# A change to a kernel

A Trainium2 kernel in raw Bass. Each change is traced through the code before it is run; then its result is given, and at the end why.

## The inputs

From the reference program:

~~~python
kernel_name = 'mk_conv_preact_d2_conv_nchw256_r2_2fc7af'
~~~

The reference program's inputs, by name, type and shape:

~~~text
x: float32 [4, 128, 48, 48]
L0_conv_w_offset: float32 [27, 128, 3, 3]
L0_conv_b_offset: float32 [27]
L0_conv_w_conv: float32 [128, 128, 3, 3]
L0_conv_b_conv: float32 [128]
L0_conv_gamma: float32 [128]
L0_conv_beta: float32 [128]
L1_conv_weight: float32 [128, 128, 3, 3]
L1_conv_bias: float32 [128]
~~~

## The kernel

This version passes the check below. Parts that the changes do not touch are left out, as marked.

~~~python
import concourse.bass as bass
from concourse import mybir
from contextlib import ExitStack
F32 = mybir.dt.float32
I32 = mybir.dt.int32
ALU = mybir.AluOpType
ACT = mybir.ActivationFunctionType
P = 128
B, H, W = 4, 48, 48
HW = H * W
TAPS = 9
PW = W + 2
TILES = 3
CP = TILES * P
ROWS = CP // W
CHUNKS = HW // CP
ALL = B * CHUNKS
GROUP = 4
EPS = 1e-5
SIDE = H + 1
TABLE = SIDE * SIDE
ROUND = 12582912.0
NEWTON = 3
RSTEPS = 4 + 2 * NEWTON
STEPS = 6
BY_TILE = (0, ALL - 1)
TAP_SETS = ((0, 1, 2), (3, 4, 5), (6, 7, 8))
LAST_SETS = ((0, 1, 2), (3, 4, 5), (6, 7), (8,))
TILE_ROWS = 3
LEAD = 4
SUMS, TURNS = 5, 3
IMAGES = 2
def copy_lag(c):
    return 1 if c in BY_TILE else 2
def conv_lag(c):
    return 1 if c in BY_TILE else 2
SPREAD = {4: (0,), 5: (1,), 6: (2, 3), 7: (4, 5), 8: (6, 7)}
FIRST_SPREAD = {5: (0, 1), 6: (2, 3), 7: (4, 5), 8: (6, 7)}
LAST_TAPS = (8,)
def offset_taps(c, i):
    if c == 0 and i < 3:
        return 1, tuple(range(3 * i, 3 * i + 3))
    if i == 0 and c + 1 < ALL:
        return c + 1, LAST_TAPS
    spread = SPREAD if c else FIRST_SPREAD
    if c + 2 < ALL and i in spread:
        return c + 2, spread[i]
    return None, ()
SHIFT_SUMS = (2, 3, 4)
FIRST_TURN, FIRST_INDEX, FIRST_V_TURN, FIRST_V_COPY = 3, 4, 7, 8
OM_TURN, MASKS, OUT_COPY, V_TURN, V_COPY = 1, 3, 5, 6, 7
INDEX_SLOTS = {(2, 1): 1, (2, 2): 2, (2, 3): 3, (3, 0): 4, (3, 1): 5, (3, 2): 6, (3, 3): 7}
IDX_SLOT, WT_SLOT = (3, 0), (3, 3)
def items(c):
    if c not in BY_TILE:
        return [[(k, t) for t in range(TILES)] for k in range(TAPS)]
    return [[(k, t) for k in taps] for t in range(TILES) for taps in (LAST_SETS if (c, t) == (ALL - 1, TILES - 1) else TAP_SETS)]
def first_item(c):
    return sum(len(items(i)) for i in range(c))
def all_items():
    return [(c, i) for c in range(ALL) for i in range(len(items(c)))]
LAST_SUMS = len(all_items()) - 3
def last_use(c, unit):
    return next(i for i, units in enumerate(items(c)) if unit in units)
def item(c, i):
    return first_item(c) + i
def sums_at(c, i, slot=3):
    return 4 * item(c, i) + slot + 1
def turns_at(c, i):
    return item(c, i) + 1
def copies_at(c, i):
    return item(c, i) - copy_lag(c) + 1
def ready_sums(c):
    return sums_at(c - 1, *WT_SLOT)
def pos_step(part):
    return part * STEPS + 1
def landed(c, i):
    return 16 * sum(len(items(e)[i]) for e in range(c + 1) if i < len(items(e)))
TILE_ENDS = [(t + 1) * len(TAP_SETS) - 1 for t in range(TILES - 1)] + [len(items(ALL - 1)) - 1]
WARM_ITEMS = (4, 5, 6)
BANDS = 4
BR = H // BANDS
BP = BR * W
HB = BP // 2
HALF = W // 2
INV_EXTRA = (1, 3)
XN_PARTS = 3
X0 = tuple(range(CHUNKS + 1))
BAND_ORDER = (1, 0, 3, 2)
MIX = 4
def build(nc, x_d, tab_d, woff_d, wconv_d, w1_d, boff_d, par_d, grid_d, out_d):
    with ExitStack() as ctx:
        def sb(name, shape, dt=F32):
            return ctx.enter_context(nc.sbuf_tensor(name, shape, dt))
        def ps(name):
            return ctx.enter_context(nc.psum_tensor(name, [P, 512], F32))
        def sem(name):
            return ctx.enter_context(nc.semaphore(name))
        x = sb("x", [P, B * HW])
        o = sb("o", [P, B * HW])
        xn = sb("xn", [P, IMAGES * PW, PW])
        g = sb("g", [P, TAPS, TILES, 4, P])
        mixed = g[:].rearrange("p k t q c -> p (k t q c)")[:, 0:MIX * PW * HALF].rearrange("p (m r w) -> p m r w", m=MIX, w=HALF)
        acc = sb("acc", [P, SUMS, TILES, P])
        cols = sb("cols", [P, TURNS, CP])
        woff = sb("woff", [P, TAPS, 27])
        wconv = sb("wconv", [P, TAPS, P])
        wcs = sb("wcs", [P, 2, TAPS, P])
        w1 = sb("w1", [P, TAPS, P])
        w1_rows = w1[:].rearrange("p (y x) c -> p y x c", x=3)
        w_mix = sb("w_mix", [P, 9, P])
        w_plus, w_minus, w_outer = (w_mix[:, i:i + 3, :] for i in (0, 3, 6))
        boff = sb("boff", [27, 1])
        params = sb("params", [P, 4])
        grid = sb("grid", [P, CHUNKS, TILES, 18])
        ident = sb("ident", [P, P])
        gavg = sb("gavg", [P, P])
        om = sb("om", [27, CP])
        mask = sb("mask", [P, TILES, 9])
        pos = sb("pos", [P, TILES, 18])
        low = sb("low", [P, TILES, 18])
        less_frac = sb("less_frac", [P, TILES, 18])
        share = sb("share", [P, 2, 2, TILES, 9])
        edge = sb("edge", [P, TILES, 18])
# ... lines 125 to 129 left out
        my = sb("my", [P, 2, TILES, 9])
        row = sb("row", [P, TILES, 9])
        idx = sb("idx", [P, 2, TILES, 9], I32)
        wt0 = sb("wt0", [P, 2, TILES, 9])
        bst = sb("bst", [P, 2 * BANDS, 6])
        mv = sb("mv", [P, 2])
        dev = sb("dev", [P, 2])
# ... lines 137 to 146 left out
        OMT = ps("OMT")
        VU = ps("VU")
        TP = (ps("TP0"), ps("TP1"))
        CO = (ps("CO0"), ps("CO1"))
        PA = (ps("PA0"), ps("PA1"))
        first = PA[0][:, 0:CP].rearrange("p (u c) -> p u c", c=P)
        wt = PA[1][:, 0:2 * 4 * TILES * 9].rearrange("p (n q t k) -> p n q t k", n=2, q=4, k=9)
        OM, OT = OMT[0:27, 0:CP], OMT[:, CP:CP + 96]
        VT, UT = VU[0:9, 0:CP], VU[0:9, CP:CP + P]
        MX = ((OMT, VU, *TP), (*CO, *PA))
# ... lines 157 to 190 left out
        bn_terms = sem("bn_terms")
        warm = sem("warm")
        std_ready = sem("std_ready")
        inv_ready = sem("inv_ready")
        bn_ready = sem("bn_ready")
        w_mixed = sem("w_mixed")
        relued = sem("relued")
        added = sem("added")
        summed = sem("summed")
        normed = sem("normed")
        mixed0 = sem("mixed0")
        mixed_ready = sem("mixed_ready")
        conv1 = sem("conv1")
        unmixed = sem("unmixed")
        finished = sem("finished")
        stored = sem("stored")
        block = ctx.enter_context(nc.Block())
        def interior(t, row, rows):
            return t[:, row:row + rows, 1:1 + W]
        def group_stats(n):
            return (VU if n < B else OMT)[:, 500:502]
        def scale_of(n):
            return gscale[:, n:n + 1]
        def shift_of(n):
            return gshift[:, n, 8:9]
        def rows_of(t, start, n):
            return t[:, start:start + n].rearrange("p (r w) -> p r w", w=W)
        def co_bank(c, t):
            return CO[(c + t) % 2] if c == ALL - 1 and c in BY_TILE else CO[c % 2]
        def add_band(eng, b, j):
            s = b * HW + j * BP
            return eng.tensor_tensor(x[:, s:s + BP], x[:, s:s + BP], o[:, s:s + BP], ALU.add)
        def mix(eng, b, h, m):
            first, rows = (0, BR + 2) if h == 0 else (h * BR + 2, BR)
            src = xn[:, b % IMAGES * PW + first:b % IMAGES * PW + first + rows, :]
            d0, d2 = src[:, :, 0:W:2], src[:, :, 2:PW:2]
            d1, d3 = src[:, :, 1:W:2], src[:, :, 3:PW:2]
            p, q, op = ((d0, d2, ALU.subtract), (d1, d2, ALU.add), (d2, d1, ALU.subtract), (d1, d3, ALU.subtract))[m]
            return eng.tensor_tensor(mixed[:, m, first:first + rows, :], p, q, op)
        @block.sync
        def _(sp):
            for i in range(0, CHUNKS, 2):
                sp.dma_start(x[:, X0[i] * CP:X0[i + 1] * CP], x_d[:, 0, X0[i] * CP:X0[i + 1] * CP]).then_inc(x0_in[i], 16)
            sp.dma_start(woff[:], woff_d).then_inc(wo_in, 16)
            sp.dma_start(boff[:], boff_d).then_inc(wo_in, 16)
            sp.dma_start(grid[:], grid_d).then_inc(gr_in, 16)
            sp.dma_start(wconv[:], wconv_d).then_inc(wc_in, 16)
            sp.dma_start(params[:], par_d).then_inc(wc_in, 16)
            for b in range(1, B):
                if b > 1:
                    sp.wait_ge(xr_in[b - 2], 16)
                sp.dma_start(x[:, b * HW:(b + 1) * HW], x_d[:, b]).then_inc(xr_in[b - 1], 16)
            sp.dma_start(w1[:], w1_d).then_inc(w1_in, 16)
            for n in range(B * BANDS):
                sp.wait_ge(finished, 2 * n + 2)
                sp.dma_start(out_d[:, n * BP:(n + 1) * BP], x[:, n * BP:(n + 1) * BP]).then_inc(stored, 16)
            sp.wait_ge(stored, 16 * B * BANDS)
        @block.gpsimd
        def _(pl):
            xn4 = xn[:].rearrange("p (b r) w -> p b r w", b=IMAGES)
            pl.memset(wz[:], 0.0).then_inc(consts, 1)
            pl.memset(eps[:], EPS).then_inc(consts, 1)
            pl.memset(last_stats[:, 0:1], float(B * HW - 2 * P)).then_inc(consts, 1)
            pl.memset(gshift[:], 0.0).then_inc(consts, 1)
            pl.memset(gavg[:], 1.0 / GROUP).then_inc(consts, 1)
            pl.memset(ident[:], 0.0).then_inc(consts, 1)
            gv = gavg[:].rearrange("p (a b) -> p a b", b=GROUP)
            pl.wait_ge(consts, 5)
            pl.affine_select(out=gv, in_=gv, compare_op=ALU.is_ge, fill=0.0, base=0,
                             pattern=[[-GROUP, P // GROUP], [0, GROUP]], channel_multiplier=1).then_inc(consts, 1)
            pl.wait_ge(consts, 7)
            pl.affine_select(out=gv, in_=gv, compare_op=ALU.is_ge, fill=0.0, base=GROUP - 1,
                             pattern=[[GROUP, P // GROUP], [0, GROUP]], channel_multiplier=-1).then_inc(consts, 1)
            pl.affine_select(out=ident[:], in_=ident[:], compare_op=ALU.not_equal, fill=1.0, base=0,
                             pattern=[[-1, P]], channel_multiplier=1).then_inc(consts, 1)
            pl.memset(xn4[:, :, 0:PW:PW - 1, :], 0.0).then_inc(consts, 1)
            pl.memset(xn4[:, :, 1:1 + H, 0:PW:PW - 1], 0.0).then_inc(consts, 1)
            for c in range(ALL):
                if c < 2:
                    pl.wait_ge(idx_ready, 2 * c + 1)
                else:
                    pl.wait_ge(sum_step, sums_at(c - 1, *IDX_SLOT))
                for i, units in enumerate(items(c)):
                    if c == 0 and i == len(TAP_SETS):
                        pl.wait_ge(idx_ready, 2)
                    if c:
                        used = max(last_use(c - 1, unit) for unit in units)
                        if i < len(items(c - 1)):
                            used = max(used, i)
                        if first_item(c - 1) + used > first_item(c) + i - LEAD:
                            pl.wait_ge(sum_step, (first_item(c - 1) + used + 1) * 4)
                    if first_item(c) + i >= LEAD:
                        pl.wait_ge(turned, first_item(c) + i - LEAD + 1)
                    for k, t in units:
                        pl.indirect_dma_start(
                            out=g[:, k, t].rearrange("p q c -> p (q c)"), out_offset=None, in_=tab_d,
                            in_offset=bass.IndirectOffsetOnAxis(ap=idx[:, c % 2, t, k:k + 1], axis=0),
                        ).then_inc(gathered[i], 16)
            def add(b):
                for j in range(0, BANDS, 2):
                    pl.wait_ge(relued, b * BANDS + (BAND_ORDER.index(j) + 1))
                    add_band(pl, b, j).then_inc(added, 1)
            def mix_band(b, h):
                pl.wait_ge(normed, b * BANDS + (h + 1))
                if b:
                    pl.wait_ge(conv1, MIX * ((b - 1) * BANDS + min(h + 2, BANDS)))
                for m in range(MIX):
                    mix(pl, b, h, m).then_inc(mixed_ready, 1)
            add(0)
            for b in range(B - 1):
                mix_band(b, 1)
                mix_band(b, 2)
                add(b + 1)
                mix_band(b, 3)
                mix_band(b + 1, 0)
            for h in range(1, BANDS):
                mix_band(B - 1, h)
        @block.tensor
        def _(pe):
            def group_mean(n):
                pe.wait_ge(group_terms, 2 * n + 1)
                nc.tensor.matmul(group_stats(n)[:, 0:1], gavg[:], mv[:, 0:1], start=True, stop=True).then_inc(group_sums, 1)
            def group_var(n):
                pe.wait_ge(group_terms, 2 * n + 2)
                nc.tensor.matmul(group_stats(n)[:, 1:2], gavg[:], dev[:, 1:2], start=True, stop=True).then_inc(group_sums, 1)
            def shift_sums(b, taps=range(TAPS)):
                if taps[0] == 0:
                    pe.wait_ge(gn_ready, b + 1)
                for k in taps:
                    last = nc.tensor.matmul(UT, gshift[:, b, 8 - k:17 - k], wconv[:, k, :], start=(k == 0), stop=(k == TAPS - 1))
                if taps[-1] == TAPS - 1:
                    last.then_inc(u_summed, 1)
            def warm_up(n, bank=PA[0]):
                for _ in range(n):
                    nc.tensor.matmul(bank[:, 0:P], gavg[:], gavg[:], start=True, stop=True)
            def offset_conv(c, taps=range(TAPS), first=0, rows=ROWS):
                row = c // CHUNKS % IMAGES * PW + c % CHUNKS * ROWS + first
                for k in taps:
                    last = nc.tensor.matmul(OM[:, first * W:(first + rows) * W], woff[:, k, :],
                                            xn[:, row + k // 3:row + k // 3 + rows, k % 3:k % 3 + W],
                                            start=(k == 0), stop=(k == TAPS - 1))
                if taps[-1] == TAPS - 1 and c < 2:
                    last.then_inc(om_ready, 1)
            def turn_offsets(tiles=range(TILES)):
                for t in tiles:
                    last = nc.tensor.transpose(OT[:, 32 * t:32 * t + 27], om[:, t * P:(t + 1) * P], ident[0:27, 0:27])
                return last
            def turn_first_offsets(part, tiles=range(TILES)):
                pe.wait_ge(om_copied, part + 1)
                turn_offsets(tiles).then_inc(om_turned, 1)
            def turn_v(c):
                if c < 2:
                    pe.wait_ge(v_ready, c + 1)
                else:
                    pe.wait_ge(sum_step, sums_at(c - 1, V_TURN, 0))
                for t in range(TILES):
                    last = nc.tensor.transpose(VT[:, t * P:(t + 1) * P], vsum[:, t, :], ident[:])
                if c == 0:
                    last.then_inc(v_turned, 1)
            def conv_shift(c, t, lo, hi):
                if c == ALL - 1 and t == 2:
# ... lines 352 to 362 left out
            def conv_item(c, i):
# ... lines 364 to 375 left out
                if c == ALL - 1 and i in TILE_ENDS:
                    last.then_inc(conved, 1)
            def turn_item(c, i):
                units = items(c)[i]
                s = first_item(c) + i
                pe.wait_ge(sum_step, (s + 1) * 4)
                if c in BY_TILE and s > 1:
                    pe.wait_ge(copied, s - 1)
                for n in range(len(units)):
                    last = nc.tensor.transpose(TP[s % 2][:, n * P:(n + 1) * P], acc[:, s % SUMS, n, :], ident[:])
                last.then_inc(turned, 1)
            pe.wait_ge(consts, 8)
            warm_up(14)
# ... lines 389 to 444 left out
                        i = SHIFT_SUMS.index(k) * (TAPS // len(SHIFT_SUMS))
                        shift_sums(b, range(i, i + TAPS // len(SHIFT_SUMS)))
            for item in order[convs:]:
                conv_item(*item)
            warm_up(12)
            pe.wait_ge(relued, 1)
            warm_up(10)
            pe.wait_ge(relued, BANDS)
            warm_up(11)
            def layer1_band(n, h, stats=None):
                if n > 1:
                    pe.wait_ge(finished, 2 * (n - 1))
                for m in range(MIX):
                    if n == 0:
                        pe.wait_ge(mixed0, m + 1)
                    else:
                        pe.wait_ge(mixed_ready, MIX * (n - 1) + m + 1)
                    for ky in range(3):
                        w = (w1_rows[:, ky, 0], w_plus[:, ky], w_minus[:, ky], w1_rows[:, ky, 2])[m]
                        r = h * BR + ky
                        last = nc.tensor.matmul(MX[h % 2][m][:, 0:HB], w, mixed[:, m, r:r + BR, :], start=(ky == 0), stop=(ky == 2))
                    last.then_inc(conv1, 1)
                    if stats is not None and m == 0:
                        group_mean(stats)
                    if stats is not None and m == 2:
                        group_var(stats)
            pe.wait_ge(w_mixed, 4)
            group_mean(B)
            group_var(B)
            warm_up(8)
            for b in range(B):
                for h in range(BANDS):
                    layer1_band(b * BANDS + h, h, b + B + 1 if h == 2 and b + 1 < B else None)
        @block.scalar
        def _(act):
            def norm_xn(b, part):
                first, last = (((0, TILE_ROWS + 1), (TILE_ROWS + 1, ROWS + 1), (ROWS + 1, H)) if b == 0 else ((0, ROWS + 1), (ROWS + 1, H)))[part]
                act.wait_ge(gn_ready, b + 1)
                nc.scalar.activation(interior(xn, b % IMAGES * PW + 1 + first, last - first), rows_of(x, b * HW + first * W, (last - first) * W),
                                     ACT.Identity, scale=scale_of(b), bias=shift_of(b)).then_inc(xn_ready, 1)
            def scale_weights(b):
                act.wait_ge(gn_ready, b + 1)
                act.wait_ge(wc_in, 32)
                if b > 1:
                    act.wait_ge(turned, turns_at((b - 1) * CHUNKS, 1))
                nc.scalar.activation(wcs[:, b % 2].rearrange("p k c -> p (k c)"), wconv[:].rearrange("p k c -> p (k c)"),
                                     ACT.Copy, scale=scale_of(b)).then_inc(wcs_ready, 1)
            def copy_u(b):
                act.wait_ge(u_summed, b + 1)
                nc.scalar.activation(ut[:, b % 2, :], UT, ACT.Copy).then_inc(u_copied, 1)
            def copy_offsets(lo=0, hi=CP):
                return nc.scalar.activation(om[:, lo:hi], OM[:, lo:hi], ACT.Identity, bias=boff[:])
            def masks(lo=0, hi=TILES):
                return nc.scalar.activation(mask[:, lo:hi], OT.rearrange("p (t n) -> p t n", n=32)[:, lo:hi, 18:27], ACT.Sigmoid)
            def copy_first_offsets(part, lo=0, hi=CP):
                act.wait_ge(om_ready, part + 1)
                copy_offsets(lo, hi).then_inc(om_copied, 1)
            def first_masks(part, lo=0, hi=TILES):
                act.wait_ge(om_turned, part + 1)
                act.wait_ge(index_step, pos_step(part))
                masks(lo, hi).then_inc(mask_ready, 1)
            def deviation_of(n):
                act.wait_ge(group_sums, 2 * n + 2)
                nc.scalar.activation(std[:, n:n + 1], group_stats(n)[:, 1:2], ACT.Sqrt, bias=eps[:]).then_inc(std_ready, 1)
            def copy_v(c):
                if c == 0:
                    act.wait_ge(v_turned, 1)
                else:
                    act.wait_ge(turned, turns_at(c - 1, FIRST_V_TURN if c == 1 else V_TURN))
                last = nc.scalar.activation(vt[:], VT, ACT.Copy)
                if c < 2:
                    last.then_inc(v_copied, 1)
            def copy_cols(c, i):
                size = len(items(c)[i]) * P
                s = first_item(c) + i
                act.wait_ge(turned, s + 1)
                nc.scalar.activation(cols[:, s % TURNS, 0:size], TP[s % 2][:, 0:size], ACT.Copy).then_inc(copied, 1)
            def copy_out_tile(t):
                lo, hi = t * P, (t + 1) * P
                act.wait_ge(conved, t + 1)
                nc.scalar.activation(o[:, (ALL - 1) * CP + lo:(ALL - 1) * CP + hi], co_bank(ALL - 1, t)[:, lo:hi],
                                     ACT.Identity, bias=params[:, 0:1]).then_inc(out_copied, 1)
            def copy_out(c):
                act.wait_ge(turned, turns_at(c + 1, conv_lag(c + 1) - 1))
                nc.scalar.activation(o[:, c * CP:(c + 1) * CP], CO[c % 2][:, 0:CP], ACT.Identity, bias=params[:, 0:1])
            def scale_item(c, i):
                act.wait_ge(gathered[i], landed(c, i))
                s = first_item(c) + i
                if 0 < s < LAST_SUMS:
                    act.wait_ge(sum_step, 4 * s)
                for n, (k, t) in enumerate(items(c)[i]):
                    last = nc.scalar.activation(first[:, n] if s < LAST_SUMS else g[:, k, t, 0, :], g[:, k, t, 0, :], ACT.Copy, scale=wt0[:, c % 2, t, k:k + 1])
                last.then_inc(scaled, 1)
            for i in range(1, CHUNKS, 2):
                act.dma_start(x[:, X0[i] * CP:X0[i + 1] * CP], x_d[:, 0, X0[i] * CP:X0[i + 1] * CP]).then_inc(x0_in[i], 16)
# ... lines 540 to 602 left out
                copy_cols(*item)
            copy_out_tile(TILES - 1)
            def relu(b):
                for j in BAND_ORDER:
                    ob = o[:, b * HW + j * BP:b * HW + (j + 1) * BP]
                    nc.scalar.activation(ob, ob, ACT.Relu, scale=bna[:, 0:1], bias=bna[:, 1:2]).then_inc(relued, 1)
            def normalise(b):
                act.wait_ge(gn_ready, b + B + 1)
                for h in range(BANDS):
                    first, last = (h * BR + 1 if h else 0), min((h + 1) * BR + 1, H)
                    if b >= IMAGES:
                        if b > IMAGES or h:
                            act.wait_ge(mixed_ready, MIX * ((b - IMAGES) * BANDS + h))
                        else:
                            act.wait_ge(mixed0, MIX)
                    nc.scalar.activation(interior(xn, b % IMAGES * PW + first + 1, last - first), rows_of(x, b * HW + first * W, (last - first) * W),
                                         ACT.Identity, scale=scale_of(b + B), bias=shift_of(b + B)).then_inc(normed, 1)
            act.wait_ge(bn_terms, 7)
            nc.scalar.activation(std[:, 2 * B:], omv[:, 1:2], ACT.Sqrt, bias=eps[:]).then_inc(std_ready, 1)
            act.wait_ge(bn_ready, 2)
            for b in range(B):
                relu(b)
                deviation_of(b + B)
                normalise(b)
        @block.vector
        def _(dve):
            def rsqrt(n, out, var):
                done = [0]
                def step(ins):
                    done[0] += 1
                    ins.then_inc(rsqrt_step, 1)
                    dve.wait_ge(rsqrt_step, n * RSTEPS + done[0])
                v, y, t, nv = (rq[:, i:i + 1] for i in range(4))
                nc.vector.tensor_scalar(nv, var, EPS, -0.5, ALU.add, ALU.mult).then_inc(rsqrt_step, 1)
                done[0] += 1
                step(nc.vector.tensor_scalar(v, var, EPS, None, ALU.add))
                step(nc.vector.tensor_scalar(t.bitcast(I32), v.bitcast(I32), 1, None, ALU.arith_shift_right))
                step(nc.vector.tensor_scalar(y.bitcast(I32), t.bitcast(I32), -1.0, float(0x5F3759DF), ALU.mult, ALU.add))
                for i in range(NEWTON):
                    step(nc.vector.tensor_scalar(t, y, y, nv, ALU.mult, ALU.mult))
                    step(nc.vector.scalar_tensor_tensor(out if i == NEWTON - 1 else y, t, 1.5, y, ALU.add, ALU.mult))
            stats_done = [0]
            def aggregate(slots):
                dve.wait_ge(stats_in, stats_done[0])
                nc.vector.bn_aggr(mv[:], bst[:, 0:slots].rearrange("p a b -> p (a b)")).then_inc(group_terms, 1)
            def deviation(n):
                dve.wait_ge(group_sums, 2 * n + 1)
                dve.wait_ge(group_terms, 2 * n + 1)
                nc.vector.tensor_tensor(dev[:, 0:1], mv[:, 0:1], group_stats(n)[:, 0:1], ALU.subtract).then_inc(dev_ready, 1)
                dve.wait_ge(dev_ready, n + 1)
                nc.vector.scalar_tensor_tensor(dev[:, 1:2], dev[:, 0:1], dev[:, 0:1], mv[:, 1:2], ALU.mult, ALU.add).then_inc(group_terms, 1)
            stds = [0]
            def inverse_std(n, out):
                stds[0] += 1
                dve.wait_ge(std_ready, stds[0])
                nc.vector.reciprocal(out, std[:, n:n + 1]).then_inc(inv_ready, 1)
                dve.wait_ge(inv_ready, stds[0] + INV_EXTRA[stds[0] > 1])
            def group_scale_std(n):
                inverse_std(n, scale_of(n))
                nc.vector.scalar_tensor_tensor(shift_of(n), group_stats(n)[:, 0:1], -1.0, scale_of(n), ALU.mult, ALU.mult).then_inc(gn_ready, 1)
            def group_scale(n, nr):
                dve.wait_ge(group_sums, 2 * n + 2)
                rsqrt(nr, scale_of(n), group_stats(n)[:, 1:2])
                nc.vector.scalar_tensor_tensor(shift_of(n), group_stats(n)[:, 0:1], -1.0, scale_of(n), ALU.mult, ALU.mult).then_inc(gn_ready, 1)
            def statistics(b):
                for j in range(CHUNKS):
                    if b == 0 and j in X0:
                        dve.wait_ge(x0_in[X0.index(j)], 16)
                    nc.vector.bn_stats(bst[:, j, :], x[:, b * HW + j * CP:b * HW + (j + 1) * CP]).then_inc(stats_in, 1)
                stats_done[0] += CHUNKS
                aggregate(CHUNKS)
            def indices(c, part, lo=0, hi=TILES):
# ... lines 675 to 684 left out
                nc.vector.tensor_scalar(low[:, n], low[:, n], ROUND - 1.0, ROUND + H - 1.0, ALU.max, ALU.min)
                nc.vector.tensor_scalar(pos[:, n], pos[:, n], -1.0, float(H), ALU.max, ALU.min).then_inc(index_step, 1)
                dve.wait_ge(index_step, s + 2)
                nc.vector.tensor_scalar(row[:, n], low[:, n, 0:9], -ROUND, float(SIDE), ALU.add, ALU.mult).then_inc(index_step, 1)
                if whole:
                    nc.vector.tensor_scalar(edge[:], pos[:], -1.0, float(H), ALU.mult, ALU.add)
                dve.wait_ge(index_step, s + 3)
                nc.vector.scalar_tensor_tensor(idx[:, c % 2, n], low[:, n, 9:18], float(b * TABLE + SIDE + 1) - ROUND, row[:, n], ALU.add, ALU.add).then_inc(idx_ready, 1)
                nc.vector.scalar_tensor_tensor(less_frac[:, n], low[:, n], -ROUND, pos[:, n], ALU.add, ALU.subtract).then_inc(index_step, 1)
                dve.wait_ge(index_step, s + 4)
                nc.vector.tensor_scalar(share[:, 0, :, n], by_axis, 1.0, None, ALU.add)
                last = nc.vector.tensor_scalar(share[:, 1, :, n], by_axis, -1.0, None, ALU.mult)
                if whole:
                    last = nc.vector.scalar_tensor_tensor(inside[:], pos[:], 1.0, edge[:], ALU.add, ALU.min)
                last.then_inc(index_step, 1)
                dve.wait_ge(mask_ready, part + 1)
                dve.wait_ge(index_step, s + 5)
                last = nc.vector.tensor_tensor(my[:, :, n], share[:, :, 0, n], mask[:, n].unsqueeze(1).to_broadcast([P, 2, hi - lo, 9]), ALU.mult)
                if whole:
                    last = nc.vector.scalar_tensor_tensor(vm[:], inside[:, :, 0:9], 1.0, mask[:], ALU.min, ALU.mult)
                last.then_inc(index_step, 1)
                dve.wait_ge(index_step, s + 6)
                flat = "p a t k -> p a (t k)"
# ... lines 708 to 711 left out
                last = nc.vector.tensor_tensor(wt0[:, c % 2, n], my[:, 0, n], share[:, 0, 1, n], ALU.mult)
                last.then_inc(wt_ready, 1)
                if whole:
                    if c:
                        dve.wait_ge(v_turned, c)
                    nc.vector.scalar_tensor_tensor(vsum[:], inside[:, :, 9:18], 1.0, vm[:], ALU.min, ALU.mult).then_inc(v_ready, 1)
            def later_indices(c, step):
                b, j = divmod(c, CHUNKS)
# ... lines 720 to 745 left out
                else:
                    dve.wait_ge(turned, turns_at(c - 2, FIRST_V_TURN if c == 2 else V_TURN))
                    nc.vector.tensor_tensor(wt[:, c % 2].rearrange("p (a b) t k -> p a b (t k)", b=2),
                                            my[:].rearrange(flat).unsqueeze(2).to_broadcast([P, 2, 2, size]),
# ... lines 750 to 752 left out
            def tile_statistics(t):
                dve.wait_ge(out_copied, t + 1)
                out = last_stats[:, 3 + 6 * (t - 1):9 + 6 * (t - 1)] if t else ost[:, ALL - 1, :]
                lo = (ALL - 1) * CP + t * P
                nc.vector.bn_stats(out, o[:, lo:lo + P]).then_inc(bn_terms, 1)
            def out_statistics(c):
                dve.wait_ge(copied, copies_at(c + 1, 1 if c + 1 in BY_TILE else OUT_COPY))
                nc.vector.bn_stats(ost[:, c, :], o[:, c * CP:(c + 1) * CP])
            def sum_item(c, i):
# ... lines 762 to 768 left out
                def prepare(slot):
                    if c and c + 1 < ALL and (i, slot) in INDEX_SLOTS:
                        later_indices(c + 1, INDEX_SLOTS[i, slot])
# ... lines 772 to 777 left out
                nc.vector.tensor_tensor(corners[:, :, 1:4, :], corners[:, :, 1:4, :],
                                        weights[:, :, 1:4].unsqueeze(3).to_broadcast([P, size, 3, P]), ALU.mult).then_inc(sum_step, 1)
                dve.wait_ge(scaled, s + 1)
                dve.wait_ge(sum_step, 4 * s + 1)
# ... lines 782 to 811 left out
            for c in range(ALL):
                b, j = c // CHUNKS + 1, c % CHUNKS
                prep = b < B
                for k in range(len(items(c))):
                    sum_item(c, k)
                    if c and k == (2 if c in BY_TILE else 7):
                        out_statistics(c - 1)
                    if c == ALL - 1 and k == 4:
# ... lines 820 to 823 left out
                    if c == ALL - 1 and k == 6:
                        dve.wait_ge(bn_terms, 2)
                        nc.vector.tensor_scalar(last_stats[:, 1:2], omv[:, 0:1], 1.0, None, ALU.mult).then_inc(bn_terms, 1)
                        nc.vector.tensor_scalar(last_stats[:, 2:3], omv[:, 1:2], float(B * HW - 2 * P), None, ALU.mult).then_inc(bn_terms, 1)
                    if c == ALL - 1 and k == 7:
                        tile_statistics(1)
                    if (c, k) == (0, FIRST_INDEX):
                        indices(1, 2)
                    if prep and (j, k) == (1, 5):
                        dve.wait_ge(xr_in[b - 1], 16)
                        statistics(b)
                    if prep and (j, k) == (2, 4):
                        deviation(b)
                    if prep and (j, k) == (3, 5):
                        group_scale(b, b - 1)
                    if c == ALL - 2 and k == 6:
                        dve.wait_ge(w1_in, 16)
                        nc.vector.tensor_scalar(w_outer, w1_rows[:, :, 0], 0.5, None, ALU.mult).then_inc(w_mixed, 1)
                        dve.wait_ge(w_mixed, 1)
                        nc.vector.scalar_tensor_tensor(w_outer, w1_rows[:, :, 2], 0.5, w_outer, ALU.mult, ALU.add).then_inc(w_mixed, 1)
                        dve.wait_ge(w_mixed, 2)
                        nc.vector.scalar_tensor_tensor(w_plus, w1_rows[:, :, 1], 0.5, w_outer, ALU.mult, ALU.add).then_inc(w_mixed, 1)
                        nc.vector.scalar_tensor_tensor(w_minus, w1_rows[:, :, 1], -0.5, w_outer, ALU.mult, ALU.add).then_inc(w_mixed, 1)
            tile_statistics(TILES - 1)
            dve.wait_ge(bn_terms, 6)
            dve.wait_ge(wc_in, 32)
            nc.vector.bn_aggr(omv[:], last_stats[:]).then_inc(bn_terms, 1)
            inverse_std(2 * B, bna[:, 2:3])
            nc.vector.scalar_tensor_tensor(bna[:, 3:4], bna[:, 2:3], -1.0, params[:, 1:2], ALU.mult, ALU.mult).then_inc(bn_terms, 1)
            nc.vector.tensor_tensor(bna[:, 0:1], bna[:, 2:3], params[:, 1:2], ALU.mult).then_inc(bn_ready, 1)
            dve.wait_ge(bn_terms, 8)
            nc.vector.scalar_tensor_tensor(bna[:, 1:2], omv[:, 0:1], bna[:, 3:4], params[:, 2:3], ALU.mult, ALU.add).then_inc(bn_ready, 1)
            def sums(b):
                def pieces(j):
                    for i in range(2):
                        s = b * HW + j * BP + i * HB
                        nc.vector.bn_stats(bst[:, 2 * j + i, :], x[:, s:s + HB]).then_inc(stats_in, 1)
                for j in range(1, BANDS, 2):
                    dve.wait_ge(relued, b * BANDS + (BAND_ORDER.index(j) + 1))
                    add_band(nc.vector, b, j).then_inc(summed, 1)
                    dve.wait_ge(summed, b * (BANDS // 2) + (j // 2 + 1))
                    pieces(j)
                for j in range(0, BANDS, 2):
                    dve.wait_ge(added, b * (BANDS // 2) + (j // 2 + 1))
                    pieces(j)
                stats_done[0] += 2 * BANDS
                aggregate(2 * BANDS)
            def finish(n, h):
                pairs = x[:, n * BP:(n + 1) * BP].rearrange("p (i two) -> p i two", two=2)
                even, odd = pairs[:, :, 0], pairs[:, :, 1]
                m0, m1, m2, m3 = (t[:, 0:HB] for t in MX[h % 2])
                s = n * 4
                dve.wait_ge(conv1, MIX * n + 2)
                nc.vector.scalar_tensor_tensor(even, m1, params[:, 3:4], even, ALU.add, ALU.add).then_inc(unmixed, 1)
                nc.vector.scalar_tensor_tensor(odd, m1, params[:, 3:4], odd, ALU.add, ALU.add).then_inc(unmixed, 1)
                dve.wait_ge(unmixed, s + 1)
                nc.vector.tensor_tensor(even, even, m0, ALU.add).then_inc(unmixed, 1)
                dve.wait_ge(conv1, MIX * n + 3)
                dve.wait_ge(unmixed, s + 2)
                nc.vector.tensor_tensor(odd, odd, m2, ALU.subtract).then_inc(unmixed, 1)
                dve.wait_ge(unmixed, s + 3)
                nc.vector.tensor_tensor(even, even, m2, ALU.add).then_inc(finished, 1)
                dve.wait_ge(conv1, MIX * n + 4)
                dve.wait_ge(unmixed, s + 4)
                nc.vector.tensor_tensor(odd, odd, m3, ALU.subtract).then_inc(finished, 1)
            sums(0)
            deviation(B)
            group_scale_std(B)
            dve.wait_ge(normed, 1)
            for m in range(MIX):
                mix(nc.vector, 0, 0, m).then_inc(mixed0, 1)
            for b in range(B - 1):
                finish(b * BANDS, 0)
                sums(b + 1)
                finish(b * BANDS + 1, 1)
                deviation(b + B + 1)
                group_scale_std(b + B + 1)
                finish(b * BANDS + 2, 2)
                finish(b * BANDS + 3, 3)
            for h in range(BANDS):
                finish((B - 1) * BANDS + h, h)
def kernel(x, L0_conv_w_offset, L0_conv_b_offset, L0_conv_w_conv, L0_conv_b_conv, L0_conv_gamma, L0_conv_beta,
           L1_conv_weight, L1_conv_bias):
# ... lines 907 to 909 left out
    def taps_first(w):
        return np.ascontiguousarray(np.transpose(w, (1, 2, 3, 0))).reshape(P, TAPS, w.shape[0])
# ... lines 912 to 931 left out
    aps = [nc.dram_tensor(name, a.shape, F32, kind="ExternalInput").ap() for name, a in arrays.items()]
    out = nc.dram_tensor("out_dram", (P, B * HW), F32, kind="ExternalOutput").ap()
# ... lines 934 to 938 left out
~~~

## The check

Each version is built for the chip and then run in the instruction-level simulator with its race detector on. The run must end, and the outputs must be finite and agree with the reference within bounds. A version can fail by a data race, a semaphore race, a deadlock, NaN or inf, wrong values, a read of memory that it has not written, or a refusal by the build. The simulator fills memory that was never written with NaN and refuses most reads of bytes that still belong to an earlier tile.

## Change 1, to the kernel above

~~~diff
--- before.py
+++ after.py
@@ -88,6 +88,19 @@
 X0 = tuple(range(CHUNKS + 1))
 BAND_ORDER = (1, 0, 3, 2)
 MIX = 4
+WIDE = 3
+PLANES = 6
+WIDE_ROOMS = PLANES + 7
+QUAD = W // 4
+QP = BR * QUAD
+def planes_of(n):
+    return PLANES if n % BANDS == WIDE else MIX
+def planes_to(n):
+    return sum(planes_of(i) for i in range(n))
+def mixes_to(n):
+    return planes_to(n) - MIX
+def unmixes_to(n):
+    return sum(11 if planes_of(i) == PLANES else 4 for i in range(n))
 def build(nc, x_d, tab_d, woff_d, wconv_d, w1_d, boff_d, par_d, grid_d, out_d):
     with ExitStack() as ctx:
         def sb(name, shape, dt=F32):
@@ -100,7 +113,11 @@
         o = sb("o", [P, B * HW])
         xn = sb("xn", [P, IMAGES * PW, PW])
         g = sb("g", [P, TAPS, TILES, 4, P])
-        mixed = g[:].rearrange("p k t q c -> p (k t q c)")[:, 0:MIX * PW * HALF].rearrange("p (m r w) -> p m r w", m=MIX, w=HALF)
+        g_flat = g[:].rearrange("p k t q c -> p (k t q c)")
+        mixed = g_flat[:, 0:MIX * PW * HALF].rearrange("p (m r w) -> p m r w", m=MIX, w=HALF)
+        wide_at, times_at = MIX * PW * HALF, MIX * PW * HALF + WIDE_ROOMS * (BR + 2) * QUAD
+        wide = g_flat[:, wide_at:times_at].rearrange("p (m r w) -> p m r w", m=WIDE_ROOMS, w=QUAD)
+        times = g_flat[:, times_at:times_at + IMAGES * 2 * (BR + 2) * PW].rearrange("p (b n r w) -> p b n r w", b=IMAGES, n=2, w=PW)
         acc = sb("acc", [P, SUMS, TILES, P])
         cols = sb("cols", [P, TURNS, CP])
         woff = sb("woff", [P, TAPS, 27])
@@ -109,6 +126,8 @@
         w1 = sb("w1", [P, TAPS, P])
         w1_rows = w1[:].rearrange("p (y x) c -> p y x c", x=3)
         w_mix = sb("w_mix", [P, 9, P])
+        w_wide = sb("w_wide", [P, 15, P])
+        w_wp, w_wm, w_w3, w_w4, w_w0 = (w_wide[:, i:i + 3, :] for i in range(0, 15, 3))
         w_plus, w_minus, w_outer = (w_mix[:, i:i + 3, :] for i in (0, 3, 6))
         boff = sb("boff", [27, 1])
         params = sb("params", [P, 4])
@@ -200,6 +219,8 @@
         normed = sem("normed")
         mixed0 = sem("mixed0")
         mixed_ready = sem("mixed_ready")
+        wide_part = sem("wide_part")
+        times_ready = sem("times_ready")
         conv1 = sem("conv1")
         unmixed = sem("unmixed")
         finished = sem("finished")
@@ -220,6 +241,8 @@
         def add_band(eng, b, j):
             s = b * HW + j * BP
             return eng.tensor_tensor(x[:, s:s + BP], x[:, s:s + BP], o[:, s:s + BP], ALU.add)
+        def wide_product(m):
+            return MX[WIDE % 2][m // 2][:, m % 2 * QP:(m % 2 + 1) * QP]
         def mix(eng, b, h, m):
             first, rows = (0, BR + 2) if h == 0 else (h * BR + 2, BR)
             src = xn[:, b % IMAGES * PW + first:b % IMAGES * PW + first + rows, :]
@@ -290,10 +313,39 @@
                 for j in range(0, BANDS, 2):
                     pl.wait_ge(relued, b * BANDS + (BAND_ORDER.index(j) + 1))
                     add_band(pl, b, j).then_inc(added, 1)
+            def mix_wide(b):
+                row = b % IMAGES * PW + WIDE * BR
+                d0, d1, d2, d3, d4, d5 = (xn[:, row:row + BR + 2, j:j + 4 * QUAD - 3:4] for j in range(6))
+                f0, f1, f2, f3 = (times[:, b % IMAGES, 0, :, j:j + 4 * QUAD - 3:4] for j in range(4))
+                e1, e3 = (times[:, b % IMAGES, 1, :, j:j + 4 * QUAD - 3:4] for j in (1, 3))
+                v1, v2, v3, v4, v0, v5, t1, t2, t3, t4, t5, t6, t7 = (wide[:, i] for i in range(WIDE_ROOMS))
+                s = 7 * b
+                pl.wait_ge(times_ready, 2 * b + 1)
+                pl.tensor_tensor(t1, d4, f2, ALU.subtract).then_inc(wide_part, 1)
+                pl.tensor_tensor(t2, d3, f1, ALU.subtract).then_inc(wide_part, 1)
+                pl.tensor_tensor(t3, d4, d2, ALU.subtract).then_inc(wide_part, 1)
+                pl.wait_ge(times_ready, 2 * b + 2)
+                pl.tensor_tensor(t4, e3, e1, ALU.subtract).then_inc(wide_part, 1)
+                pl.wait_ge(wide_part, s + 2)
+                pl.tensor_tensor(v1, t1, t2, ALU.add).then_inc(mixed_ready, 1)
+                pl.tensor_tensor(v2, t1, t2, ALU.subtract).then_inc(mixed_ready, 1)
+                pl.wait_ge(wide_part, s + 4)
+                pl.tensor_tensor(v3, t3, t4, ALU.add).then_inc(mixed_ready, 1)
+                pl.tensor_tensor(v4, t3, t4, ALU.subtract).then_inc(mixed_ready, 1)
+                pl.tensor_tensor(t5, f0, f2, ALU.subtract).then_inc(wide_part, 1)
+                pl.tensor_tensor(t6, d5, d3, ALU.subtract).then_inc(wide_part, 1)
+                pl.tensor_tensor(t7, f3, f1, ALU.subtract).then_inc(wide_part, 1)
+                pl.wait_ge(wide_part, s + 5)
+                pl.tensor_tensor(v0, t3, t5, ALU.add).then_inc(mixed_ready, 1)
+                pl.wait_ge(wide_part, s + 7)
+                pl.tensor_tensor(v5, t6, t7, ALU.subtract).then_inc(mixed_ready, 1)
             def mix_band(b, h):
                 pl.wait_ge(normed, b * BANDS + (h + 1))
                 if b:
-                    pl.wait_ge(conv1, MIX * ((b - 1) * BANDS + min(h + 2, BANDS)))
+                    pl.wait_ge(conv1, planes_to((b - 1) * BANDS + (BANDS if h == WIDE else min(h + 2, WIDE))))
+                if h == WIDE:
+                    mix_wide(b)
+                    return
                 for m in range(MIX):
                     mix(pl, b, h, m).then_inc(mixed_ready, 1)
             add(0)
@@ -454,11 +506,19 @@
             def layer1_band(n, h, stats=None):
                 if n > 1:
                     pe.wait_ge(finished, 2 * (n - 1))
+                if h == WIDE:
+                    for m in range(PLANES):
+                        pe.wait_ge(mixed_ready, mixes_to(n) + m + 1)
+                        for ky in range(3):
+                            w = (w_wp[:, ky], w_wm[:, ky], w_w3[:, ky], w_w4[:, ky], w_w0[:, ky], w1_rows[:, ky, 2])[m]
+                            last = nc.tensor.matmul(wide_product(m), w, wide[:, m, ky:ky + BR, :], start=(ky == 0), stop=(ky == 2))
+                        last.then_inc(conv1, 1)
+                    return
                 for m in range(MIX):
                     if n == 0:
                         pe.wait_ge(mixed0, m + 1)
                     else:
-                        pe.wait_ge(mixed_ready, MIX * (n - 1) + m + 1)
+                        pe.wait_ge(mixed_ready, mixes_to(n) + m + 1)
                     for ky in range(3):
                         w = (w1_rows[:, ky, 0], w_plus[:, ky], w_minus[:, ky], w1_rows[:, ky, 2])[m]
                         r = h * BR + ky
@@ -468,7 +528,7 @@
                         group_mean(stats)
                     if stats is not None and m == 2:
                         group_var(stats)
-            pe.wait_ge(w_mixed, 4)
+            pe.wait_ge(w_mixed, 11)
             group_mean(B)
             group_var(B)
             warm_up(8)
@@ -612,11 +672,16 @@
                     first, last = (h * BR + 1 if h else 0), min((h + 1) * BR + 1, H)
                     if b >= IMAGES:
                         if b > IMAGES or h:
-                            act.wait_ge(mixed_ready, MIX * ((b - IMAGES) * BANDS + h))
+                            act.wait_ge(mixed_ready, mixes_to((b - IMAGES) * BANDS + (h if h < WIDE - 1 else WIDE) + 1))
                         else:
                             act.wait_ge(mixed0, MIX)
                     nc.scalar.activation(interior(xn, b % IMAGES * PW + first + 1, last - first), rows_of(x, b * HW + first * W, (last - first) * W),
                                          ACT.Identity, scale=scale_of(b + B), bias=shift_of(b + B)).then_inc(normed, 1)
+            def times_rows(b):
+                act.wait_ge(normed, (b + 1) * BANDS)
+                row = b % IMAGES * PW + WIDE * BR
+                for n, factor in enumerate((4.0, 2.0)):
+                    nc.scalar.activation(times[:, b % IMAGES, n], xn[:, row:row + BR + 2, :], ACT.Copy, scale=factor).then_inc(times_ready, 1)
             act.wait_ge(bn_terms, 7)
             nc.scalar.activation(std[:, 2 * B:], omv[:, 1:2], ACT.Sqrt, bias=eps[:]).then_inc(std_ready, 1)
             act.wait_ge(bn_ready, 2)
@@ -624,6 +689,7 @@
                 relu(b)
                 deviation_of(b + B)
                 normalise(b)
+                times_rows(b)
         @block.vector
         def _(dve):
             def rsqrt(n, out, var):
@@ -836,7 +902,7 @@
                         deviation(b)
                     if prep and (j, k) == (3, 5):
                         group_scale(b, b - 1)
-                    if c == ALL - 2 and k == 6:
+                    if c == ALL - 3 and k == 6:
                         dve.wait_ge(w1_in, 16)
                         nc.vector.tensor_scalar(w_outer, w1_rows[:, :, 0], 0.5, None, ALU.mult).then_inc(w_mixed, 1)
                         dve.wait_ge(w_mixed, 1)
@@ -844,6 +910,19 @@
                         dve.wait_ge(w_mixed, 2)
                         nc.vector.scalar_tensor_tensor(w_plus, w1_rows[:, :, 1], 0.5, w_outer, ALU.mult, ALU.add).then_inc(w_mixed, 1)
                         nc.vector.scalar_tensor_tensor(w_minus, w1_rows[:, :, 1], -0.5, w_outer, ALU.mult, ALU.add).then_inc(w_mixed, 1)
+                    if c == ALL - 2 and k == 5:
+                        dve.wait_ge(w_mixed, 4)
+                        nc.vector.tensor_scalar(w_wp, w_plus, -1.0 / 3.0, None, ALU.mult).then_inc(w_mixed, 1)
+                        nc.vector.tensor_scalar(w_wm, w_minus, -1.0 / 3.0, None, ALU.mult).then_inc(w_mixed, 1)
+                        nc.vector.tensor_scalar(w_w0, w1_rows[:, :, 0], 1.0 / 24.0, None, ALU.mult).then_inc(w_mixed, 1)
+                    if c == ALL - 2 and k == 6:
+                        dve.wait_ge(w_mixed, 7)
+                        nc.vector.scalar_tensor_tensor(w_w4, w1_rows[:, :, 2], 1.0 / 6.0, w_w0, ALU.mult, ALU.add).then_inc(w_mixed, 1)
+                        dve.wait_ge(w_mixed, 8)
+                        nc.vector.scalar_tensor_tensor(w_w3, w1_rows[:, :, 1], 1.0 / 12.0, w_w4, ALU.mult, ALU.add).then_inc(w_mixed, 1)
+                        nc.vector.tensor_scalar(w_w0, w1_rows[:, :, 0], 0.25, None, ALU.mult).then_inc(w_mixed, 1)
+                        dve.wait_ge(w_mixed, 9)
+                        nc.vector.scalar_tensor_tensor(w_w4, w1_rows[:, :, 1], -1.0 / 12.0, w_w4, ALU.mult, ALU.add).then_inc(w_mixed, 1)
             tile_statistics(TILES - 1)
             dve.wait_ge(bn_terms, 6)
             dve.wait_ge(wc_in, 32)
@@ -868,22 +947,59 @@
                     pieces(j)
                 stats_done[0] += 2 * BANDS
                 aggregate(2 * BANDS)
+            def finish_wide(n):
+                fours = x[:, n * BP:(n + 1) * BP].rearrange("p (i four) -> p i four", four=4)
+                even, odd = fours[:, :, 0:4:2], fours[:, :, 1:4:2]
+                y0, y1, y2, y3 = (fours[:, :, i] for i in range(4))
+                m1, m2, m3, m4, m0, m5 = (wide_product(m) for m in range(PLANES))
+                s, p = unmixes_to(n), planes_to(n)
+                dve.wait_ge(conv1, p + 1)
+                nc.vector.scalar_tensor_tensor(fours, m1.unsqueeze(2).to_broadcast([P, QP, 4]), params[:, 3:4], fours, ALU.add, ALU.add).then_inc(unmixed, 1)
+                dve.wait_ge(conv1, p + 2)
+                dve.wait_ge(unmixed, s + 1)
+                nc.vector.tensor_tensor(even, even, m2.unsqueeze(2).to_broadcast([P, QP, 2]), ALU.add).then_inc(unmixed, 1)
+                nc.vector.tensor_tensor(odd, odd, m2.unsqueeze(2).to_broadcast([P, QP, 2]), ALU.subtract).then_inc(unmixed, 1)
+                dve.wait_ge(conv1, p + 3)
+                dve.wait_ge(unmixed, s + 2)
+                nc.vector.tensor_tensor(y0, y0, m3, ALU.add).then_inc(unmixed, 1)
+                nc.vector.scalar_tensor_tensor(y2, m3, 4.0, y2, ALU.mult, ALU.add).then_inc(unmixed, 1)
+                dve.wait_ge(unmixed, s + 3)
+                nc.vector.scalar_tensor_tensor(y1, m3, 2.0, y1, ALU.mult, ALU.add).then_inc(unmixed, 1)
+                nc.vector.scalar_tensor_tensor(y3, m3, 8.0, y3, ALU.mult, ALU.add).then_inc(unmixed, 1)
+                dve.wait_ge(conv1, p + 4)
+                dve.wait_ge(unmixed, s + 4)
+                nc.vector.tensor_tensor(y0, y0, m4, ALU.add).then_inc(unmixed, 1)
+                dve.wait_ge(unmixed, s + 5)
+                nc.vector.scalar_tensor_tensor(y2, m4, 4.0, y2, ALU.mult, ALU.add).then_inc(unmixed, 1)
+                dve.wait_ge(unmixed, s + 6)
+                nc.vector.scalar_tensor_tensor(y1, m4, -2.0, y1, ALU.mult, ALU.add).then_inc(unmixed, 1)
+                dve.wait_ge(unmixed, s + 7)
+                nc.vector.scalar_tensor_tensor(y3, m4, -8.0, y3, ALU.mult, ALU.add).then_inc(unmixed, 1)
+                dve.wait_ge(conv1, p + 5)
+                dve.wait_ge(unmixed, s + 8)
+                nc.vector.tensor_tensor(y0, y0, m0, ALU.add).then_inc(finished, 1)
+                dve.wait_ge(conv1, p + 6)
+                dve.wait_ge(unmixed, s + 11)
+                nc.vector.tensor_tensor(y3, y3, m5, ALU.add).then_inc(finished, 1)
             def finish(n, h):
+                if h == WIDE:
+                    finish_wide(n)
+                    return
                 pairs = x[:, n * BP:(n + 1) * BP].rearrange("p (i two) -> p i two", two=2)
                 even, odd = pairs[:, :, 0], pairs[:, :, 1]
                 m0, m1, m2, m3 = (t[:, 0:HB] for t in MX[h % 2])
-                s = n * 4
-                dve.wait_ge(conv1, MIX * n + 2)
+                s, p = unmixes_to(n), planes_to(n)
+                dve.wait_ge(conv1, p + 2)
                 nc.vector.scalar_tensor_tensor(even, m1, params[:, 3:4], even, ALU.add, ALU.add).then_inc(unmixed, 1)
                 nc.vector.scalar_tensor_tensor(odd, m1, params[:, 3:4], odd, ALU.add, ALU.add).then_inc(unmixed, 1)
                 dve.wait_ge(unmixed, s + 1)
                 nc.vector.tensor_tensor(even, even, m0, ALU.add).then_inc(unmixed, 1)
-                dve.wait_ge(conv1, MIX * n + 3)
+                dve.wait_ge(conv1, p + 3)
                 dve.wait_ge(unmixed, s + 2)
                 nc.vector.tensor_tensor(odd, odd, m2, ALU.subtract).then_inc(unmixed, 1)
                 dve.wait_ge(unmixed, s + 3)
                 nc.vector.tensor_tensor(even, even, m2, ALU.add).then_inc(finished, 1)
-                dve.wait_ge(conv1, MIX * n + 4)
+                dve.wait_ge(conv1, p + 4)
                 dve.wait_ge(unmixed, s + 4)
                 nc.vector.tensor_tensor(odd, odd, m3, ALU.subtract).then_inc(finished, 1)
             sums(0)
~~~

### Trace

1. Hunks, in order.
- Constants: WIDE=3, PLANES=6, WIDE_ROOMS=13, QUAD=12, QP=144, plus `planes_to`, `mixes_to` and `unmixes_to`.
- `wide` and `times` become views of `g`, beside `mixed`.
- New `w_wide` [P,15,P], and semaphores `wide_part` and `times_ready`.
- `wide_product(m)`: banks MX[1] = (CO0, CO1, PA0, PA1).
- GpSimd: `mix_wide`, and new `conv1` waits in `mix_band`.
- TensorE: a six-plane branch in `layer1_band`; `w_mixed` target 4 becomes 11.
- ScalarE: `normalise` waits, and `times_rows`.
- VectorE: weight mixes at ALL-3 and ALL-2, `finish_wide`, and recounted waits in `finish`.

2. Space in `g`: 9·3·4·128 = 13824 elements. `mixed` takes 4·50·24 = 4800, `wide` 13·14·12 = 2184 (to 6984), and `times` 2·2·14·50 = 2800 (to 9784). It fits. `w_wide` adds 7680 bytes. The large printed tensors (x, o 73728; xn 20000; g 55296; acc, cols, the weights and small ones) come to roughly 199 KB. Some declarations are left out, but the visible ones leave several KiB under about 208 KiB.

3. Could `times` overwrite gathered data still in use? It is first written after `act.wait_ge(normed, (b + 1) * BANDS)`, which follows `gn_ready` 5. VectorE raises that after the last sums, the turn chain, `out_copied` and `bn_terms`. Gathers were awaited by `gathered[i]`. Closed.

4. Weights. Counts: four at ALL-3, then w_wp, w_wm and w_w0 give 7. w_w4 waits 7 and gives 8; w_w3 waits 8 and gives 9; the new w_w0 gives 10 (its old value was read by w_w4, done at 8). The second w_w4 waits 9, so w_w3 has read it, and gives 11. TensorE waits `w_mixed, 11`. Values: w_plus is half the sum, so -1/3 of it is -1/6 of the sum. w_w3 = g0/24 + g1/12 + g2/6, w_w4 flips g1, w_w0 = g0/4. These are the four-output, three-tap coefficients.

5. Inputs: v1 = d4-4d2+d3-4d1; v2 = t1-t2; v3 and v4 = (d4-d2) ± 2(d3-d1); v0 = d4-5d2+4d0; v5 = d5-5d3+4d1. All match the transform. Slice j=5 runs 5 to 49, inside 50 columns. Rows 36..49 stay in the image's slot. `wide_part` waits s+2, s+4, s+5 and s+7 each cover the t planes used.

6. Counts of `mixed_ready`: image 0 contributes 4+4+6 = 14, and (1,0) brings 18. `mixes_to(1)=0`, `mixes_to(3)=8`, `mixes_to(4)=14`, `mixes_to(5)=18`. These match GpSimd's order 1,2,3,4. ACT at b=2, h=1 waits 4. At h=2 (rows 26..37) it waits 14, needed because the wide band reads rows 36, 37. b=3, h=0 waits 18, which includes band (1,0). The last image's `mixes_to(15)` = 66-4 = 62 equals the preceding total. `times` slot reuse at b=2 follows the 14 wait.

7. Buffer reuse: `mix_band(1,0)` waits planes_to(2)=8, h=1 and h=2 wait 12, and h=3 waits 18. Band 3 no longer reads `mixed`, so 12 is enough for rows 26..37. `wide` is reused only after all six planes were multiplied.

8. Deadlock? `mix_wide(0)` needs `times_ready` 2, issued before relu(2) and normalise(2); `add(1)` before it needs only relu(1). TensorE band 3 needs finished 4, from finish(0) and finish(1). Image 1's wide mix needs conv1 18, all from earlier bands. Nothing circles.

9. `finish_wide` counts: 1, then 2 and 3, then 4..7, then 8..11, equal to `unmixes_to`'s 11. Each same-slice update waits on its predecessor: y1 waits s+3, m4 updates wait s+4..s+7, y0 waits s+8, y3 waits s+11. The output formulas y0..y3 use 1, 2, 4, 8 with correct signs. Every instruction has one PSUM input.

10. Banks. `MX[WIDE % 2][m // 2][:, m % 2 * QP:(m % 2 + 1) * QP]` puts planes 0 and 1 in CO0, 2 and 3 in CO1, 4 and 5 in PA0. The second plane's `start=True` clears bits, not data, so the first plane's finished product survives. Are the accesses kept apart? VectorE executes `dve.wait_ge(conv1, p + 1)` and reads m1 from CO0 columns 0..143. TensorE, after plane 0's `last.then_inc(conv1, 1)`, waits only `mixed_ready, mixes_to(n) + 2`, raised by GpSimd's v2, and then writes CO0 columns 144..287 over all partitions. For n=3 with conv1 at 13: VectorE may read CO0 while TensorE writes CO0. No semaphore from VectorE stands between planes.

11. Same again: `conv1, p + 3` reads CO1 while plane 3 is written there, and `conv1, p + 5` reads PA0 while plane 5 is written there. The Trainium skill's PSUM page says a TensorE write and a VectorE read in the same bank and quadrant collide even at disjoint columns, and the hardware does not arbitrate.

12. Does the unchanged code share this habit? `finish` reads one bank per plane and starts at conv1 p+2, with later planes in other banks. `group_var` writes OMT at h=2, but VectorE reaches that band's finish only after `group_scale_std`, behind that very matmul. `co_bank` alternates banks for the last tiles, and `first_masks` waits `index_step` before reading OT beside VectorE. So the printed code orders same-bank accesses; the new pairs do not.

13. Can it overlap in time? If TensorE runs ahead while VectorE is still in finish(n-1), the paired plane may already be done. If TensorE is paced by GpSimd's v planes, VectorE sits waiting at p+1 and starts its 576-element update as plane 1 goes into the same bank. That is plausible for the last image, where no other GpSimd work is left and v2 follows v1 by one instruction.

14. Weighing: arithmetic, counts, reuse and space close. The one open fault is the unordered read and write of one PSUM bank by VectorE and TensorE in the wide band. It is unordered on every schedule, though actual overlap depends on timing. The forecast is a PSUM bank conflict; if no overlap occurs and only bytes are compared, the version would pass.

Verdict before the run: it fails with a data race (chance of passing: 36 in 100).

### Result

The version failed with a data race.

~~~text
PsumBankConflict: PSUM bank conflict (core 0): DVE READ(CO0) and the earlier PE WRITE(CO0) both use PSUM bank 4, partitions 0-31, and nothing orders them: the earlier instruction is PE instruction #1460 and engine DVE is only synchronized with PE instructions through #1457.
Prior Instruction I-4628 :  PE Matmult out=[dt.float32@CO0_set+144:[[512, 128], [1, 144]]] in=[dt.float32@g_set+4992:[[13824, 128], [1, 144]], dt.float32@w_wide_set+640:[[1920, 128], [1, 128]]] start_tensor_calc=False stop_tensor_calc=True tile_size=(128, 128) tile_position=(0, 0)  update:S[conv1]++1
Current Instruction I-9566 : DVE TensorScalarPtr wait:S[conv1]>=13 out=[dt.float32@x_set+1728:[[9216, 128], [1, 576]]] in=[dt.float32@CO0_set:[[512, 128], [1, 144], [0, 4]], dt.float32@params_set+3:[[4, 128], [1, 1]], dt.float32@x_set+1728:[[9216, 128], [1, 576]]] op0=AluOpType.add reverse0=False op1=AluOpType.add reverse1=False apply_transpose=False is_tensor_scalar_addr=False is_scalar_tensor_tensor=True is_tensor_tensor_scan=False negate_second_output=False  update:S[unmixed]++1
~~~

## Trying a fix

Steps 10 and 11 found this fault: DVE's first read of CO0, behind conv1>=13, is unordered with PE #1460, which writes columns 144 to 287. VectorE must wait for a bank's second plane; CO1 and PA0 need the same.

~~~diff
--- before.py
+++ after.py
@@ -954,5 +954,5 @@
                 m1, m2, m3, m4, m0, m5 = (wide_product(m) for m in range(PLANES))
                 s, p = unmixes_to(n), planes_to(n)
-                dve.wait_ge(conv1, p + 1)
+                dve.wait_ge(conv1, p + 2)
                 nc.vector.scalar_tensor_tensor(fours, m1.unsqueeze(2).to_broadcast([P, QP, 4]), params[:, 3:4], fours, ALU.add, ALU.add).then_inc(unmixed, 1)
                 dve.wait_ge(conv1, p + 2)
@@ -960,5 +960,5 @@
                 nc.vector.tensor_tensor(even, even, m2.unsqueeze(2).to_broadcast([P, QP, 2]), ALU.add).then_inc(unmixed, 1)
                 nc.vector.tensor_tensor(odd, odd, m2.unsqueeze(2).to_broadcast([P, QP, 2]), ALU.subtract).then_inc(unmixed, 1)
-                dve.wait_ge(conv1, p + 3)
+                dve.wait_ge(conv1, p + 4)
                 dve.wait_ge(unmixed, s + 2)
                 nc.vector.tensor_tensor(y0, y0, m3, ALU.add).then_inc(unmixed, 1)
@@ -976,5 +976,5 @@
                 dve.wait_ge(unmixed, s + 7)
                 nc.vector.scalar_tensor_tensor(y3, m4, -8.0, y3, ALU.mult, ALU.add).then_inc(unmixed, 1)
-                dve.wait_ge(conv1, p + 5)
+                dve.wait_ge(conv1, p + 6)
                 dve.wait_ge(unmixed, s + 8)
                 nc.vector.tensor_tensor(y0, y0, m0, ALU.add).then_inc(finished, 1)
~~~

Each bank is now read only after both of its planes, at p+2, p+4 and p+6. TensorE next writes these banks two bands later, behind `finished`, so reads are ordered on that side too. The stronger waits cannot deadlock: planes 1, 3 and 5 need GpSimd's planes, not this band's VectorE updates. No count or space changes. A fault in the new wide band that the stop at n=3 hid remains possible, but its printed counts agree. Chance of passing: 88 in 100.

The patched version passed the check.

The run confirms that the check accepts the patched version, which was not run on a chip. The patch cures the fault: both planes of a bank are multiplied before VectorE reads it. It gives up the overlap of those reads with planes 1, 3 and 5, and leaves the second waits for `p + 2`, `p + 4` and `p + 6` redundant. PA1 holds no wide plane, so plane 5 could go there instead. No run tested the three waits singly.

## Why change 1 failed

A TensorE write and a VectorE read that touch the same quadrant of one PSUM bank must be ordered; disjoint columns are not enough. The rule comes from the Trainium skill's PSUM page, where an overlap in one bank and quadrant raises an error and mostly gives the reader wrong data. Before the change each plane of a band had a bank of its own, so against the band's other planes a wait for that plane was enough. Overlap on a chip was not run.

The trace in hindsight. The forecast was right. Steps 10 and 11 decided it, and they hold. The doubt left in steps 13 and 14, whether the accesses must overlap in time, is settled: the check asks for an order, not for an overlap. Step 11's pairs in CO1 and PA0 are real by the code but were not run to a message; the patched version orders them too. Step 2's space estimate partly rested on left-out declarations, and the build accepted it.

To carry over. When a change packs two matmul products into one PSUM bank, check that each read of the first is ordered against the matmuls of the second that touch the same quadrants: either the read waits for them, or they wait for the read. Disjoint columns do not separate TensorE writes from VectorE reads.
